# A change to a kernel

A Trainium2 kernel in raw Bass. Each change is traced through the code before it is run; then its result is given, and at the end why.

## The inputs

From the reference program:

~~~python
kernel_name = 'mk_xattn_ffn_d1_seqx_r4_57d4df'
~~~

The reference program's inputs, by name, type and shape:

~~~text
x: float32 [16, 112, 256]
ctx_1024: float32 [16, 375, 256]
mask_BxS2_ik0: int32 [16, 375]
L0_xattn_Wq: float32 [256, 256]
L0_xattn_bq: float32 [256]
L0_xattn_Wk: float32 [256, 256]
L0_xattn_bk: float32 [256]
L0_xattn_Wv: float32 [256, 256]
L0_xattn_bv: float32 [256]
L0_xattn_Wo: float32 [256, 256]
L0_xattn_bo: float32 [256]
L0_ffn_router_w: float32 [256, 8]
L0_ffn_w1: float32 [8, 256, 512]
L0_ffn_w2: float32 [8, 512, 256]
~~~

## The kernel

This version passes the check below. Parts that the changes do not touch are left out, as marked.

~~~python
from contextlib import ExitStack
import concourse.bass as bass
from concourse import mybir
F32 = mybir.dt.float32
F32R = mybir.dt.float32r
I32 = mybir.dt.int32
ALU = mybir.AluOpType
ACT = mybir.ActivationFunctionType
AX = mybir.AxisListType
P = 128
B, S, D = 16, 112, 256
C = 375
CP = C + 1
H, DK = 16, 16
E, F = 8, 512
KD = D // P
KF = F // P
KT = 3
CT = C // KT
PAIRS = H // 2
QUADS = H // 4
T = B * S
NT = T // P
GB = 4
NG = B // GB
SG = GB * S
# ... lines 27 to 31 left out
NEG = -1.0e9
NEG_HI = -1000079360.0
NEG_LO = NEG - NEG_HI
LN_EPS = 1e-5
GATE_EPS = 1e-9
# ... lines 37 to 53 stand in the diff
                     router_w, w1, w2, out):
    ctx = ExitStack()
    with ctx:
        def sem(name):
            return ctx.enter_context(nc.semaphore(name))
        base = (nc.sbuf_base + 63) // 64 * 64
        cursor = {"at": base, "top": base}
        def sb(name, shape, dt=F32):
            size = 4
            for n in shape[1:]:
                size *= n
            off = cursor["at"]
            cursor["at"] += (size + 63) // 64 * 64
            cursor["top"] = max(cursor["top"], cursor["at"])
            return nc.alloc_sbuf_tensor_at(name, shape, dt, offset=off)
        ident = sb("ident", [P, P])
        th = sb("attn_t_hi", [P, KD, T], F32R)
        tl = sb("attn_t_lo", [P, KD, T], F32R)
        wh = sb("attn_w_hi", [P, 4, KD, D], F32R)
        wl = sb("attn_w_lo", [P, 4, KD, D], F32R)
# ... lines 74 to 83 stand in the diff
        rstd = sb("rstd", [P, B])
# ... lines 85 to 100 left out
        c_raw = [sb(f"ctx_raw{p}", [P, KD, CP]) for p in range(2)]
        ch = [sb(f"ctx_hi{p}", [P, KD, CP], F32R) for p in range(2)]
# ... lines 103 to 127 stand in the diff
        hf = [sb(f"h_f32{p}", [P, KF, TG]) for p in range(2)]
# ... lines 129 to 137 left out
        both = sb("both_experts", [P, NT + 1, E], F32R)
# ... lines 139 to 149 left out
        earlier = sb("earlier", [P, P], F32R)
# ... lines 151 to 163 left out
        w_raw = w_raw0, (sb("w1_raw1", [P, KD, F]), sb("w2_raw1", [P, KF, D]))
# ... lines 165 to 181 stand in the diff
        zeros_set, const_set, ident_set, filled = (sem(n) for n in (
            "zeros_set", "const_set", "ident_set", "filled"))
        wh_ready, wl_ready, rw_ready = (sem(n) for n in (
# ... lines 185 to 198 stand in the diff
            "ot_ready", "ott_done", "rsum_ready", "an_ready", "at_done"))
        th_ready, tl_ready = (sem(n) for n in (
            "th_ready", "tl_ready"))
        stats_ready, mom_ready, std_ready, rstd_ready, xn_ready = (sem(n) for n in (
            "stats_ready", "mom_ready", "std_ready", "rstd_ready", "xn_ready"))
        xt_done, xh_ready, xl_ready = (sem(n) for n in (
            "xt_done", "xh_ready", "xl_ready"))
        qproj_done, qf_ready, qh_ready, ql_ready = (sem(n) for n in (
# ... lines 207 to 229 left out
        def early(b, n):
            return isinstance(b.n, int) and b.n < n
        def has(b):
            return not isinstance(b.n, int) or 0 <= b.n < B
# ... lines 234 to 238 left out
        def _(sp):
# ... lines 240 to 246 left out
            def load_keep(b):
                if not early(b, 2):
# ... lines 249 to 295 stand in the diff
            def load_weight(n, w):
                sp.dma_start(wraw[n], w.rearrange("k p n -> p k n")).then_inc(aw_in[n], 16)
            def write_queries(g):
                sp.wait_ge(qh_ready, g + 1)
# ... lines 300 to 306 stand in the diff
            load_weight(0, wk_t)
            sp.wait_ge(zeros_set, 1)
            load_ctx(first)
# ... lines 310 to 355 stand in the diff
            sp.wait_ge(tri_set, 1)
# ... lines 357 to 403 left out
        def _(pool):
# ... lines 405 to 414 left out
            def ctx_low(b):
                pool.wait_ge(ch_ready, b.n + 1)
                pool.tensor_tensor(cl[b.par][:, :, :], c_raw[b.par][:, :, :], ch[b.par][:, :, :].bitcast(F32),
                                   ALU.subtract).then_inc(cl_ready, 1)
            def key_low(b):
# ... lines 420 to 436 stand in the diff
                if g >= 2:
# ... lines 438 to 447 stand in the diff
                    what, value = fills[n]
                    pool.memset(what.bitcast(F32), value).then_inc(filled, 1)
                    pool.wait_ge(filled, n + 1)
# ... lines 451 to 483 stand in the diff
            pool.memset(both[:, NT, :].bitcast(F32), 0.0)
            pool.memset(zeros[:, :], 0.0).then_inc(tri_set, 1)
            pool.wait_ge(tri_set, 1)
# ... lines 487 to 493 stand in the diff
                                   bo_b[:, :].rearrange("p (a n) -> p a n", a=1).to_broadcast([P, 2, D]),
                                   ALU.add).then_inc(xb_ready, 1)
# ... lines 496 to 526 left out
        def _(act):
# ... lines 528 to 530 left out
            def ctx_high(b):
                act.wait_ge(ctx_in[b.par], 32 * (b.turn + 1))
                if early(b, 2):
                    act.wait_ge(zeros_set, 1)
                else:
                    act.wait_ge(vproj_done, 2 * (b.n - 1))
                act.copy(ch[b.par][:, :, :], c_raw[b.par][:, :, :]).then_inc(ch_ready, 1)
            def key_high(b):
# ... lines 539 to 550 stand in the diff
                    act.wait_ge(pv_done, QUADS * b.n + j - 1)
                act.activation(pf[j % 2][:, :, :], ps[0:CT, BK_ST:BK_ST + KT, 0:4 * S], ACT.Exp).then_inc(pf_ready, 1)
            def out_copy(b):
                act.wait_ge(pv_done, QUADS * (b.n + 1))
                if not early(b, 1):
                    act.wait_ge(ott_done, b.n)
                act.copy(ot[:, :], ps[:, BK_OUT, 0:QUADS * S]).then_inc(ot_ready, 1)
# ... lines 558 to 564 left out
            def x_high(g):
# ... lines 566 to 568 left out
                act.copy(xh[g % 2][:, :, :], ps[:, 0:2, 0:SG]).then_inc(xh_ready, 1)
            def q_high(g):
                act.wait_ge(qf_ready, 2 * (g + 1))
                if g >= 2:
                    act.wait_ge(q_written[g % 2], 96)
                act.copy(qh[g % 2][:, :, :], qf[:, :, :]).then_inc(qh_ready, 1)
            first = Batch(0, 0)
# ... lines 576 to 581 stand in the diff
            key_high(first)
            x_std(1)
            ctx_high(second)
# ... lines 585 to 590 stand in the diff
            x_high(2)
            x_std(3)
            q_high(2)
# ... lines 594 to 624 stand in the diff
                if g >= 2:
# ... lines 626 to 639 left out
            def silu(t):
# ... lines 641 to 644 left out
                src = ps[:, 2 * t.par:2 * t.par + 2, :].rearrange("p a (b n) -> p (a b) n", b=2)
# ... lines 646 to 679 left out
        def _(dve):
            def attn_weight_low(n):
# ... lines 682 to 741 stand in the diff
# ... lines 742 to 762 left out
            def queries(g):
                for t in range(KD):
# ... lines 765 to 767 left out
                    dve.tensor_scalar(qf[:, t, :], ps[:, (2, BK_OUT)[t], 0:SG], bq_c[:, t:t + 1], DK ** -0.5,
                                      ALU.add, ALU.mult).then_inc(qf_ready, 1)
            second, third = first.after(1), first.after(2)
# ... lines 771 to 778 stand in the diff
            normalise_x(1)
# ... lines 780 to 791 stand in the diff
# ... lines 792 to 794 left out
# ... lines 795 to 802 stand in the diff
                .then_inc(rw_ready, 1)
# ... lines 804 to 826 stand in the diff
# ... lines 827 to 829 left out
            def residual(g):
                dve.wait_ge(oproj_done, g + 1)
                dve.wait_ge(xb_ready, g + 1)
                dve.tensor_tensor(x2[:, 2 * g:2 * g + 2, :], ps[:, g, :].rearrange("p (n d) -> p n d", n=2),
                                  x2[:, 2 * g:2 * g + 2, :], ALU.add).then_inc(resid_added, 1)
# ... lines 835 to 867 left out
            logits, shifted, expd, picked, rest, t0, t1, second, cw = gates
# ... lines 869 to 1005 left out
        def _(pe):
# ... lines 1007 to 1025 left out
            def project_values(b, k3):
                if k3 == 0:
                    if early(b, 1):
                        pe.wait_ge(kf_ready, 2)
                    elif has(b.after(1)):
                        pe.wait_ge(kf_ready, 2 * (b.n + 2))
                    else:
                        pe.wait_ge(an_ready, b.n - 2)
                m = slice(k3 * CT, (k3 + 1) * CT)
                last = product(ps[0:CT, BK_KV + k3 // 2, D * (k3 % 2):D * (k3 % 2) + D],
                               [(c[b.par][:, k, m], w[:, 2, k, :]) for k in range(KD)
# ... lines 1037 to 1068 stand in the diff
                if j == 0:
                    pe.wait_ge(vx_ready, 2 * (b.n + 1))
                    if not early(b, 1):
                        pe.wait_ge(ot_ready, b.n)
# ... lines 1073 to 1079 stand in the diff
                pe.wait_ge(ot_ready, b.n + 1)
                if has(b.after(2)):
                    pe.wait_ge(vx_ready, 2 * (b.n + 3))
                else:
                    pe.wait_ge(an_ready, b.n)
                for j in range(QUADS):
                    last = pe.transpose(ps[0:S, BK_KV + 1, P * j:P * (j + 1)], ot[:, S * j:S * (j + 1)], ident[:, :])
                last.then_inc(ott_done, 1)
# ... lines 1088 to 1094 stand in the diff
            def turn(b):
                after, before = b.after(1), b.after(-1)
                def heads(*numbers):
                    if has(after):
                        head_scores(after, numbers)
                def scores(j):
                    if has(b):
                        quad_scores(b, j)
                def outputs(of, j):
                    if has(of):
                        quad_outputs(of, j)
                def values(k3):
                    if has(after):
                        project_values(after, k3)
                heads(0, 1)
                values(0)
                heads(2)
                outputs(before, 2)
                heads(3, 4)
                scores(0)
                heads(5)
                values(1)
                heads(6)
                outputs(before, 3)
                heads(7, 8)
                scores(1)
                heads(9)
                values(2)
                heads(10)
                outputs(b, 0)
                heads(11, 12)
                scores(2)
                heads(13)
                if has(before):
                    out_transpose(before)
                heads(14, 15)
# ... lines 1131 to 1141 stand in the diff
# ... lines 1142 to 1171 left out
            for t in range(KD):
# ... lines 1173 to 1179 stand in the diff
            project_queries(3)
            head_scores(first, range(8, H))
# ... lines 1182 to 1195 stand in the diff
                    m = slice((2 * g + a) * P, (2 * g + a + 1) * P)
# ... lines 1197 to 1264 left out
            def step(t):
# ... lines 1266 to 1268 left out
                    rows_transpose(t.after(1))
# ... lines 1270 to 1277 stand in the diff
            for g in range(NTG):
# ... lines 1279 to 1294 left out
def kernel(x, ctx_1024, mask_BxS2_ik0, L0_xattn_Wq, L0_xattn_bq, L0_xattn_Wk, L0_xattn_bk, L0_xattn_Wv,
           L0_xattn_bv, L0_xattn_Wo, L0_xattn_bo, L0_ffn_router_w, L0_ffn_w1, L0_ffn_w2):
    import numpy as np
    import concourse.bacc as bacc
# ... lines 1299 to 1317 stand in the diff
        "w2": np.ascontiguousarray(np.asarray(L0_ffn_w2)).reshape(E, KF, P, D),
    }
    nc = bacc.Bacc("TRN2", target_bir_lowering=False, num_devices=1)
    args = [nc.dram_tensor(n, a.shape, mybir.dt.from_np(a.dtype), kind="ExternalInput").ap()
            for n, a in arrays.items()]
    args.append(nc.dram_tensor("out", (NT, P, D), F32, kind="ExternalOutput").ap())
# ... lines 1324 to 1326 left out
~~~

## The check

Each version is built for the chip and then run in the instruction-level simulator with its race detector on. The run must end, and the outputs must be finite and agree with the reference within bounds. A version can fail by a data race, a semaphore race, a deadlock, NaN or inf, wrong values, a read of memory that it has not written, or a refusal by the build. The simulator fills memory that was never written with NaN and refuses most reads of bytes that still belong to an earlier tile.

## Change 1, to the kernel above

~~~diff
--- before.py
+++ after.py
@@ -37,17 +37,18 @@
 PARTS = 3
 HALF = H // 2
 R_MASK, R_MAX, ROWS = 96, 98, 100
+RINGS = 3
 VC = 32
 MAGIC = 0x5f3759df
 BK_ST, BK_MAX, BK_KV, BK_OUT = 0, 3, 5, 7
 BK_AT = BK_MAX + 1
 BK_T, BK_LT, BK_L, BK_RANK, BK_Y = 6, 5, 4, 6, 4
 N_FILLS = 8
-LOOPS = (B - 6) // 2
 class Batch:
     def __init__(self, i, off):
         self.i, self.off = i, off
         self.par, self.turn, self.n = off % 2, i + off // 2, 2 * i + off
+        self.ring, self.lap = off % RINGS, off // RINGS
     def after(self, k):
         return Batch(self.i, self.off + k)
 def xattn_moe_kernel(nc, x_rows, x_tiles, ctx_t, mask, wq_t, wk_t, wv_t, wo_t, bq, bk, bv, bo,
@@ -74,10 +75,10 @@
         rw_raw = sb("router_raw", [P, KD, E])
         rwh = sb("router_hi", [P, KD, E], F32R)
         rwl = sb("router_lo", [P, KD, E], F32R)
-        bv_b = sb("bv_b", [P, D])
         bo_b = sb("bo_b", [P, D])
         bq_c = sb("bq_c", [P, KD])
         bk_c = sb("bk_c", [P, KD])
+        bv_c = sb("bv_c", [P, KD])
         stats = sb("stats", [P, B, 6])
         moments = sb("moments", [P, B, 2])
         std = sb("std", [P, B])
@@ -103,25 +104,32 @@
         cl = [sb(f"ctx_lo{p}", [P, KD, CP], F32R) for p in range(2)]
         keep = [sb(f"keep{p}", [P, CP]) for p in range(2)]
         m_all = sb("mask_all", [B, CP], I32)
-        m_rows = sb("mask_rows", [B, 3, CP], F32R)
+        m_rows = sb("mask_rows", [B, 4, CP], F32R)
+        masked = sb("masked", [B, CP])
         keep_all = sb("keep_all", [B, CP])
         kf = sb("k_f32", [P, KD, CP])
         kh = sb("k_hi", [P, KD, CP], F32R)
         kl = sb("k_lo", [P, KD, CP], F32R)
-        ks = [sb(f"k_stack{p}", [P, PAIRS, CP], F32R) for p in range(2)]
-        qs = [sb(f"q_stack{p}", [P, PAIRS, 2 * S], F32R) for p in range(2)]
+        ks = [sb(f"k_stack{p}", [P, HALF, CP], F32R) for p in range(RINGS - 1)]
+        qs = [sb(f"q_stack{p}", [P, HALF, 2 * S], F32R) for p in range(RINGS - 1)]
         vx = [sb(f"v_wide{p}", [CT, KT, H, VC]) for p in range(2)]
         pf = [sb(f"probs{p}", [CT, KT, 4 * S]) for p in range(2)]
         ot = sb("out_t", [P, QUADS * S])
         neg_max = sb("neg_max", [S, H])
-        mx_h = sb("max_hi", [H, S], F32R)
-        mx_l = sb("max_lo", [H, S], F32R)
+        mx_q = sb("max_cols", [S, 2, H], F32R)
+        mx = sb("max_rows", [2 * H, S], F32R)
         rsum = sb("rsum", [S, H])
         ah = sb("attn_rows", [S, D])
+        xr_at = cursor["at"]
         xr = sb("x_rows_sb", [S, B, D])
         qh = [sb(f"q_hi{p}", [P, KD, SG], F32R) for p in range(2)]
         ql = [sb(f"q_lo{p}", [P, KD, SG], F32R) for p in range(2)]
         qf = sb("q_f32", [P, KD, SG])
+        queries_end, cursor["at"] = cursor["at"], xr_at
+        ks.append(sb(f"k_stack{RINGS - 1}", [P, HALF, CP], F32R))
+        qs.append(sb(f"q_stack{RINGS - 1}", [P, HALF, 2 * S], F32R))
+        assert cursor["at"] <= xr_at + 4 * (B * D + KD * SG), "the last ring lies where x and the first q_hi were"
+        cursor["at"] = queries_end
         cursor["at"] = attn_start
         x2 = sb("x2", [P, NT, D])
         assert cursor["at"] <= attn_start + 6 * KD * CP * 4, "x2 lies where the context's parts were"
@@ -165,17 +173,16 @@
         w1h, w1l, w2h, w2l = zip(expert_even, expert_buffers(1))
         assert cursor["top"] <= nc.sbuf_usable_end, (cursor, nc.sbuf_usable_end)
         ps = ctx.enter_context(nc.psum_tensor("ps", [P, 8, 512], F32))
-        k_scratch = [nc.dram_tensor(f"k_scratch{p}", [KD, H // KD, PARTS, DK, CP], F32).ap() for p in range(2)]
-        mask_scratch = nc.dram_tensor("mask_scratch", [B, 2, CP], F32).ap()
+        mask_scratch = nc.dram_tensor("mask_scratch", [B, 4, CP], F32).ap()
         keep_scratch = nc.dram_tensor("keep_scratch", [B, CP], F32).ap()
-        q_scratch = nc.dram_tensor("q_scratch", [KD, H // KD, PARTS, DK, T], F32).ap()
+        q_scratch = nc.dram_tensor("q_scratch", [KD, PARTS, P, T], F32).ap()
         sorted_x = nc.dram_tensor("sorted_x", [STEPS * TG, D], F32).ap()
         sorted_y = nc.dram_tensor("sorted_y", [STEPS * TG, D], F32).ap()
         aw_in = [sem(f"aw_in{n}") for n in range(4)]
         ctx_in = [sem(f"ctx_in{p}") for p in range(2)]
-        k_written = [sem(f"k_written{p}") for p in range(2)]
-        stacked = [[sem(f"stacked{p}_{f}") for f in range(2)] for p in range(2)]
-        mx_stacked = [sem(f"mx_stacked{p}") for p in range(2)]
+        k_stacked = [sem(f"k_stacked{p}") for p in range(RINGS)]
+        q_stacked = [sem(f"q_stacked{p}") for p in range(RINGS)]
+        mx_stacked = [sem(f"mx_stacked{p}") for p in range(RINGS)]
         q_written = [sem(f"q_written{p}") for p in range(2)]
         bias_in, vo_bias_in, xr_first_in, xr_rest_in, x2_in, rw_in = (sem(n) for n in (
             "bias_in", "vo_bias_in", "xr_first_in", "xr_rest_in", "x2_in", "rw_in"))
@@ -185,14 +192,14 @@
             "wh_ready", "wl_ready", "rw_ready"))
         ch_ready, cl_ready = (sem(n) for n in ("ch_ready", "cl_ready"))
         keep_in = [sem(f"keep_in{p}") for p in range(2)]
-        mask_in, mask_pad, mask_rows_ready, mask_written = (sem(n) for n in (
-            "mask_in", "mask_pad", "mask_rows_ready", "mask_written"))
+        mask_in, mask_pad, masked_set, mask_rows_ready, mask_written = (sem(n) for n in (
+            "mask_in", "mask_pad", "masked_set", "mask_rows_ready", "mask_written"))
         kproj_done, kf_ready, kh_ready, kl_ready = (sem(n) for n in (
             "kproj_done", "kf_ready", "kh_ready", "kl_ready"))
         vproj_done, vx_ready = (sem(n) for n in (
             "vproj_done", "vx_ready"))
-        smax_done, max_read, maxt_done, mx_ready = (sem(n) for n in (
-            "smax_done", "max_read", "maxt_done", "mx_ready"))
+        smax_done, max_read, max_split, maxt_done, mx_ready = (sem(n) for n in (
+            "smax_done", "max_read", "max_split", "maxt_done", "mx_ready"))
         st_done, pf_ready, pv_done = (sem(n) for n in (
             "st_done", "pf_ready", "pv_done"))
         ot_ready, ott_done, rsum_ready, an_ready, at_done = (sem(n) for n in (
@@ -249,47 +256,41 @@
                     sp.wait_ge(kf_ready, KD * (b.n - 1))
                 sp.dma_start(keep[b.par][:, :], keep_scratch[bass.ds(b.n, 1), :].to_broadcast([P, CP]))\
                     .then_inc(keep_in[b.par], 16)
-            def write_keys(b):
-                sp.wait_ge(kh_ready, b.n + 1)
+            def stack_queries(b):
+                if not early(b, RINGS):
+                    sp.wait_ge(st_done, QUADS * (b.n - RINGS + 1))
+                if b.n >= RINGS - 1:
+                    sp.wait_ge(filled, N_FILLS)
+                for a in range(2):
+                    row = PARTS * DK * a
+                    sp.dma_start(qs[b.ring][row:row + PARTS * DK, :, S * a:S * (a + 1)].bitcast(F32),
+                                 q_scratch[a, :, :, S * b.n:S * (b.n + 1)]
+                                 .rearrange("c (d q) n -> (c d) q n", q=HALF)).then_inc(q_stacked[b.ring], 16)
+                sp.dma_start(ks[b.ring][R_MASK:ROWS, :, :].bitcast(F32),
+                             mask_scratch[b.n:b.n + 1, :, :].rearrange("a p n -> p a n")
+                             .to_broadcast([4, HALF, CP])).then_inc(q_stacked[b.ring], 16)
+            def stack_keys(b):
                 for c, src in enumerate((kh, kh, kl)):
-                    if src is kl:
-                        sp.wait_ge(kl_ready, b.n + 1)
-                    for t in range(KD):
-                        sp.dma_start(k_scratch[b.par][t, :, c, :, :], src[:, t, :].bitcast(F32))\
-                            .then_inc(k_written[b.par], 16)
-            def stack_half(b, f):
-                if not early(b, 2):
-                    sp.wait_ge(st_done, QUADS * (b.n - 2) + 2 * (f + 1))
-                sp.wait_ge(k_written[b.par], 96 * (b.turn + 1))
-                pairs = slice(f * PAIRS // 2, (f + 1) * PAIRS // 2)
-                sp.dma_start(ks[b.par][0:R_MASK, pairs, :].bitcast(F32),
-                             k_scratch[b.par][f].rearrange("(q a) c d n -> (a c d) q n", a=2))\
-                    .then_inc(stacked[b.par][f], 16)
-                for a in range(2):
-                    sp.dma_start(qs[b.par][48 * a:48 * a + 48, pairs, S * a:S * a + S].bitcast(F32),
-                                 q_scratch[f, :, :, :, bass.ds(S * b.n, S)]
-                                 .rearrange("(q a) c d n -> a (c d) q n", a=2)[a])\
-                        .then_inc(stacked[b.par][f], 16)
-                sp.dma_start(ks[b.par][R_MASK:R_MASK + 2, pairs, :].bitcast(F32),
-                             mask_scratch[bass.ds(b.n, 1), :, :].rearrange("a p n -> p a n")
-                             .to_broadcast([2, PAIRS // 2, CP])).then_inc(stacked[b.par][f], 16)
+                    if c != 1:
+                        sp.wait_ge((kh_ready, kl_ready)[c // 2], b.n + 1)
+                    for a in range(2):
+                        row = DK * (PARTS * a + c)
+                        sp.dma_start(ks[b.ring][row:row + DK, :, :].bitcast(F32), src[:, a, :].bitcast(F32))\
+                            .then_inc(k_stacked[b.ring], 16)
             def stack_max(b):
-                sp.wait_ge(mx_ready, 2 * (b.n + 1))
-                for r, src in ((0, mx_h), (1, mx_l)):
-                    sp.dma_start(qs[b.par][R_MAX + r:R_MAX + r + 1, :, :].bitcast(F32)
-                                 .rearrange("p q (a n) -> p (q a) n", a=2),
-                                 src[:, :].bitcast(F32)).then_inc(mx_stacked[b.par], 16)
+                sp.wait_ge(mx_ready, b.n + 1)
+                sp.dma_start(qs[b.ring][R_MAX:ROWS, :, :].bitcast(F32)
+                             .rearrange("p q (a n) -> p (q a) n", a=2), mx[:, :].bitcast(F32))\
+                    .then_inc(mx_stacked[b.ring], 16)
             def turn(b):
+                if has(b.after(2)):
+                    stack_queries(b.after(2))
+                    stack_keys(b.after(2))
                 if has(b.after(4)):
                     load_ctx(b.after(4))
                     load_keep(b.after(4))
-                if has(b.after(2)):
-                    write_keys(b.after(2))
-                    stack_half(b.after(2), 0)
                 if has(b.after(1)):
                     stack_max(b.after(1))
-                if has(b.after(2)):
-                    stack_half(b.after(2), 1)
             first = Batch(0, 0)
             def load_rows(group, done):
                 sp.dma_start(xr[:, group, :], x_rows[group].rearrange("b s d -> s b d")).then_inc(done, 16)
@@ -300,7 +301,7 @@
                 sp.wait_ge(ql_ready, g + 1)
                 for c, src in enumerate((qh, ql, qh)):
                     for t in range(KD):
-                        sp.dma_start(q_scratch[t, :, c, :, SG * g:SG * g + SG],
+                        sp.dma_start(q_scratch[t, c, :, SG * g:SG * g + SG],
                                      src[g % 2][:, t, :].bitcast(F32)).then_inc(q_written[g % 2], 16)
             second = first.after(1)
             sp.dma_start(m_all[:, 0:C], mask).then_inc(mask_in, 16)
@@ -310,46 +311,39 @@
             load_rows(slice(0, GB), xr_first_in)
             sp.dma_start(bk_c[:, :], bk).then_inc(bias_in, 16)
             sp.dma_start(bq_c[:, :], bq).then_inc(bias_in, 16)
+            sp.dma_start(bv_c[:, :], bv).then_inc(bias_in, 16)
             load_weight(1, wq_t)
-            sp.wait_ge(mask_rows_ready, 4)
+            sp.wait_ge(mask_rows_ready, 1)
             sp.dma_start(keep_scratch, keep_all[:, :]).then_inc(mask_written, 16)
-            sp.dma_start(mask_scratch, m_rows[:, 0:2, :].bitcast(F32)).then_inc(mask_written, 16)
+            sp.dma_start(mask_scratch, m_rows[:, :, :].bitcast(F32)).then_inc(mask_written, 16)
             load_rows(slice(GB, B), xr_rest_in)
             sp.wait_ge(mask_written, 32)
             load_keep(first)
             load_keep(second)
             load_weight(2, wv_t)
-            sp.dma_start(bv_b[:, :], bv.to_broadcast([P, D])).then_inc(vo_bias_in, 16)
             load_ctx(second)
             load_weight(3, wo_t)
             sp.dma_start(bo_b[:, :], bo.to_broadcast([P, D])).then_inc(vo_bias_in, 16)
             sp.dma_start(rw_raw[:, :, :], router_w.rearrange("k p n -> p k n")).then_inc(rw_in, 16)
-            write_keys(first)
+            stack_keys(first)
             write_queries(0)
             sp.wait_ge(q_written[0], 96)
-            sp.wait_ge(filled, 3)
-            for f in range(2):
-                stack_half(first, f)
+            sp.wait_ge(filled, 2)
+            stack_queries(first)
             load_ctx(first.after(2))
             load_keep(first.after(2))
-            write_keys(second)
+            stack_keys(second)
             write_queries(1)
             load_ctx(first.after(3))
             load_keep(first.after(3))
-            sp.wait_ge(filled, N_FILLS)
+            sp.wait_ge(filled, 6)
+            stack_queries(second)
             write_queries(2)
             write_queries(3)
-            stack_half(second, 0)
             stack_max(first)
-            stack_half(second, 1)
             for p in range(2):
                 sp.wait_ge(q_written[p], 96 * NG // 2)
-            turn(first)
-            turn(first.after(1))
-            with sp.Fori(0, LOOPS) as i:
-                for off in (2, 3):
-                    turn(Batch(i, off))
-            for b in range(2 + 2 * LOOPS, B):
+            for b in range(B):
                 turn(Batch(0, b))
             sp.wait_ge(vproj_done, 2 * B)
             sp.dma_start(x2[:, :, :], x_tiles.rearrange("n p d -> p n d")).then_inc(x2_in, 16)
@@ -420,17 +414,18 @@
                 pool.wait_ge(kh_ready, b.n + 1)
                 if not early(b, 1):
                     before = b.after(-1)
-                    pool.wait_ge(k_written[before.par], 96 * (before.turn + 1))
+                    pool.wait_ge(k_stacked[before.ring], 96 * (before.lap + 1))
                 pool.tensor_tensor(kl[:, :, :], kf[:, :, :], kh[:, :, :].bitcast(F32), ALU.subtract)\
                     .then_inc(kl_ready, 1)
             def mask_rows():
                 pool.wait_ge(mask_in, 16)
                 pool.wait_ge(mask_pad, 1)
-                for r, value in enumerate((NEG_HI, NEG_LO, -1.0)):
-                    pool.tensor_scalar(m_rows[:, r, :], m_all[:, :], 0.0, value, ALU.is_equal, ALU.mult)\
-                        .then_inc(mask_rows_ready, 1)
-                pool.wait_ge(mask_rows_ready, 3)
-                pool.tensor_scalar(keep_all[:, :], m_rows[:, 2, :].bitcast(F32), 1.0, None, ALU.add)\
+                pool.tensor_scalar(masked[:, :], m_all[:, :], 0.0, None, ALU.is_equal).then_inc(masked_set, 1)
+                pool.memset(m_rows[:, 2:4, :].bitcast(F32), 1.0)
+                pool.wait_ge(masked_set, 1)
+                for r, value in enumerate((NEG_HI, NEG_LO)):
+                    pool.tensor_scalar(m_rows[:, r, :], masked[:, :], value, None, ALU.mult)
+                pool.tensor_scalar(keep_all[:, :], masked[:, :], -1.0, 1.0, ALU.mult, ALU.add)\
                     .then_inc(mask_rows_ready, 1)
             def query_low(g):
                 pool.wait_ge(qh_ready, g + 1)
@@ -438,10 +433,9 @@
                     pool.wait_ge(q_written[g % 2], 96)
                 pool.tensor_tensor(ql[g % 2][:, :, :], qf[:, :, :], qh[g % 2][:, :, :].bitcast(F32), ALU.subtract)\
                     .then_inc(ql_ready, 1)
-            fills = [(ks[0][R_MASK:ROWS, :, :], 1.0), (qs[0][0:R_MASK, :, :], 0.0), (qs[0][R_MASK:ROWS, :, :], 1.0),
-                     (vx[0][:, :, :, DK:VC], 1.0),
-                     (ks[1][R_MASK:ROWS, :, :], 1.0), (qs[1][0:R_MASK, :, :], 0.0), (qs[1][R_MASK:ROWS, :, :], 1.0),
-                     (vx[1][:, :, :, DK:VC], 1.0)]
+            fills = [(qs[0][0:R_MASK, :, :], 0.0), (qs[0][R_MASK:ROWS, :, :], 1.0), (vx[0][:, :, :, DK:VC], 1.0),
+                     (qs[1][0:R_MASK, :, :], 0.0), (qs[1][R_MASK:ROWS, :, :], 1.0), (vx[1][:, :, :, DK:VC], 1.0),
+                     (qs[2][0:R_MASK, :, :], 0.0), (qs[2][R_MASK:ROWS, :, :], 1.0)]
             assert len(fills) == N_FILLS
             def fill(numbers):
                 for n in numbers:
@@ -451,33 +445,30 @@
             first = Batch(0, 0)
             second = first.after(1)
             mask_rows()
-            fill(range(0, 2))
             ctx_low(first)
             pool.wait_ge(cl_ready, 1)
-            fill(range(2, 4))
+            fill(range(0, 2))
             key_low(first)
             ctx_low(second)
             query_low(0)
             pool.wait_ge(ql_ready, 1)
-            fill(range(4, N_FILLS))
+            fill(range(2, 6))
             key_low(second)
             query_low(1)
             query_low(2)
             ctx_low(first.after(2))
             query_low(3)
+            for p in range(2):
+                pool.wait_ge(q_written[p], 96 * NG // 2)
+            fill(range(6, N_FILLS))
             def turn(b):
                 if has(b.after(2)):
                     key_low(b.after(2))
                 if has(b.after(3)):
                     ctx_low(b.after(3))
-            turn(first)
-            turn(first.after(1))
-            with pool.Fori(0, LOOPS) as i:
-                for off in (2, 3):
-                    turn(Batch(i, off))
-            for b in range(2 + 2 * LOOPS, B + 1):
+            for b in range(B + 1):
                 turn(Batch(0, b))
-            pool.wait_ge(tl_ready, B)
+            pool.wait_ge(tl_ready, KD * B)
             pool.memset(rph[:, :, :].bitcast(F32), 0.0)
             pool.memset(rpl[:, :, :].bitcast(F32), 0.0).then_inc(pads_set, 1)
             pool.memset(ones[:, :].bitcast(F32), 1.0)
@@ -487,7 +478,7 @@
             pool.affine_select(out=earlier[:, :], in_=ones[:, :].bitcast(F32), compare_op=ALU.is_gt, fill=0.0, base=0,
                                pattern=[[1, P]], channel_multiplier=-1).then_inc(tri_set, 1)
             pool.wait_ge(x2_in, 16)
-            pool.wait_ge(vo_bias_in, 32)
+            pool.wait_ge(vo_bias_in, 16)
             for g in range(NTG):
                 pair = slice(2 * g, 2 * g + 2)
                 pool.tensor_tensor(x2[:, pair, :], x2[:, pair, :],
@@ -539,12 +530,25 @@
                 act.wait_ge(kf_ready, 2 * (b.n + 1))
                 if not early(b, 1):
                     before = b.after(-1)
-                    act.wait_ge(k_written[before.par], 96 * (before.turn + 1))
+                    act.wait_ge(k_stacked[before.ring], 96 * (before.lap + 1))
                 act.copy(kh[:, :, :], kf[:, :, :]).then_inc(kh_ready, 1)
+            def values(b, last):
+                v = vx[b.par][:, :, :, 0:DK]
+                if not last:
+                    if not early(b, 2):
+                        act.wait_ge(pv_done, QUADS * (b.n - 1))
+                    act.wait_ge(vproj_done, 2 * b.n + 1)
+                    act.copy(v[:, 0:2, :, :], ps[0:CT, BK_KV, :].rearrange("p (k h d) -> p k h d", k=2, h=H))\
+                        .then_inc(vx_ready, 1)
+                else:
+                    act.wait_ge(vproj_done, 2 * b.n + 2)
+                    act.copy(v[:, 2, :, :], ps[0:CT, BK_KV + 1, 0:D].rearrange("p (h d) -> p h d", h=H))\
+                        .then_inc(vx_ready, 1)
             def attn_high(b):
                 act.wait_ge(at_done, b.n + 1)
-                act.copy(th[:, :, bass.ds(S * b.n, S)],
-                         ps[:, BK_AT, 0:KD * S].rearrange("p (k n) -> p k n", k=KD)).then_inc(th_ready, 1)
+                for k in range(KD):
+                    act.activation(th[:, k, S * b.n:S * (b.n + 1)], ps[:, BK_AT, S * k:S * (k + 1)], ACT.Identity,
+                                   bias=bv_c[:, k:k + 1]).then_inc(th_ready, 1)
             def exps(b, j):
                 act.wait_ge(st_done, QUADS * b.n + j + 1)
                 if not (early(b, 1) and j < 2):
@@ -576,6 +580,7 @@
             second = first.after(1)
             attn_weight(0)
             ctx_high(first)
+            act.wait_ge(bias_in, 48)
             x_std(0)
             attn_weight(1)
             x_high(0)
@@ -585,6 +590,8 @@
             attn_weight(2)
             q_high(0)
             x_high(1)
+            values(first, False)
+            values(first, True)
             x_std(2)
             key_high(second)
             q_high(1)
@@ -594,31 +601,33 @@
             x_high(3)
             ctx_high(first.after(2))
             q_high(3)
+            key_high(first.after(2))
             attn_weight(3)
             act.wait_ge(rw_in, 16)
             act.copy(rwh[:, :, :], rw_raw[:, :, :]).then_inc(rw_ready, 1)
             def turn(b):
+                after, before = b.after(1), b.after(-1)
+                if has(b.after(2)) and b.n:
+                    key_high(b.after(2))
                 if has(b):
                     exps(b, 0)
-                if has(b.after(-1)):
-                    out_copy(b.after(-1))
-                if has(b.after(2)):
-                    key_high(b.after(2))
+                if has(after):
+                    values(after, False)
+                if has(before):
+                    out_copy(before)
                 if has(b):
                     exps(b, 1)
+                if has(after):
+                    values(after, True)
+                if has(b):
+                    exps(b, 2)
                 if has(b.after(3)):
                     ctx_high(b.after(3))
+                if has(before):
+                    attn_high(before)
                 if has(b):
-                    exps(b, 2)
                     exps(b, 3)
-                if has(b.after(-1)):
-                    attn_high(b.after(-1))
-            turn(first)
-            turn(first.after(1))
-            with act.Fori(0, LOOPS) as i:
-                for off in (2, 3):
-                    turn(Batch(i, off))
-            for b in range(2 + 2 * LOOPS, B + 1):
+            for b in range(B + 1):
                 turn(Batch(0, b))
             def flat_high(g):
                 act.wait_ge(ft_done, g + 1)
@@ -682,60 +691,53 @@
                 dve.wait_ge(wh_ready, n + 1)
                 dve.tensor_tensor(wl[:, n, :, :], wraw[n], wh[:, n, :, :].bitcast(F32), ALU.subtract)\
                     .then_inc(wl_ready, 1)
-            def keys(b):
-                dve.wait_ge(keep_in[b.par], 16 * (b.turn + 1))
-                for t in range(KD):
-                    dve.wait_ge(kproj_done, 2 * b.n + t + 1)
-                    if t == 0 and not early(b, 1):
+            def keys(b, t):
+                if t == 0:
+                    dve.wait_ge(keep_in[b.par], 16 * (b.turn + 1))
+                    if not early(b, 1):
                         dve.wait_ge(kl_ready, b.n)
-                    dve.scalar_tensor_tensor(out=kf[:, t, :], in0=ps[:, BK_KV + t, 0:CP], scalar=bk_c[:, t:t + 1],
-                                             in1=keep[b.par][:, :], op0=ALU.add, op1=ALU.mult)\
-                        .then_inc(kf_ready, 1)
-            def values(b, last):
-                v = vx[b.par][:, :, :, 0:DK]
-                bias = bv_b[0:CT, :].rearrange("p (a h d) -> p a h d", a=1, h=H).to_broadcast([CT, 2, H, DK])
-                if not last:
-                    if not early(b, 2):
-                        dve.wait_ge(pv_done, QUADS * (b.n - 1))
-                    dve.wait_ge(vproj_done, 2 * b.n + 1)
-                    dve.tensor_tensor(v[:, 0:2, :, :],
-                                      ps[0:CT, BK_KV, :].rearrange("p (k h d) -> p k h d", k=2, h=H), bias, ALU.add)\
-                        .then_inc(vx_ready, 1)
-                else:
-                    dve.wait_ge(vproj_done, 2 * b.n + 2)
-                    dve.tensor_tensor(v[:, 2, :, :], ps[0:CT, BK_KV + 1, 0:D].rearrange("p (h d) -> p h d", h=H),
-                                      bias[:, 0, :, :], ALU.add).then_inc(vx_ready, 1)
+                dve.wait_ge(kproj_done, 2 * b.n + t + 1)
+                dve.scalar_tensor_tensor(out=kf[:, t, :], in0=ps[:, BK_KV + t, 0:CP], scalar=bk_c[:, t:t + 1],
+                                         in1=keep[b.par][:, :], op0=ALU.add, op1=ALU.mult).then_inc(kf_ready, 1)
             def attn_low(b):
-                dve.wait_ge(th_ready, b.n + 1)
-                col = bass.ds(S * b.n, S)
-                dve.tensor_tensor(tl[:, :, col], ps[:, BK_AT, 0:KD * S].rearrange("p (k n) -> p k n", k=KD),
-                                  th[:, :, col].bitcast(F32), ALU.subtract).then_inc(tl_ready, 1)
+                for k in range(KD):
+                    dve.wait_ge(th_ready, KD * b.n + k + 1)
+                    col = slice(S * b.n, S * (b.n + 1))
+                    dve.scalar_tensor_tensor(out=tl[:, k, col], in0=ps[:, BK_AT, S * k:S * (k + 1)],
+                                             scalar=bv_c[:, k:k + 1], in1=th[:, k, col].bitcast(F32),
+                                             op0=ALU.add, op1=ALU.subtract).then_inc(tl_ready, 1)
+            def maxima(b, turns):
+                for s in turns:
+                    dve.wait_ge(smax_done, H * b.n + s + 1)
+                    if s == 0 and not early(b, 1):
+                        dve.wait_ge(max_split, 2 * b.n)
+                    dve.tensor_reduce(neg_max[:, s:s + 1], ps[0:S, BK_MAX + s % 2, 0:CP], AX.X, ALU.max,
+                                      negate=True).then_inc(max_read, 1)
+            def split_max(b):
+                dve.wait_ge(max_read, H * (b.n + 1))
+                if not early(b, 1):
+                    dve.wait_ge(maxt_done, b.n)
+                dve.tensor_copy(mx_q[:, 0, :], neg_max[:, :]).then_inc(max_split, 1)
+                dve.wait_ge(max_split, 2 * b.n + 1)
+                dve.tensor_tensor(mx_q[:, 1, :], neg_max[:, :], mx_q[:, 0, :].bitcast(F32), ALU.subtract)\
+                    .then_inc(max_split, 1)
             def max_rows(b):
                 dve.wait_ge(maxt_done, b.n + 1)
                 if not early(b, 1):
                     before = b.after(-1)
-                    dve.wait_ge(mx_stacked[before.par], 32 * (before.turn + 1))
-                dve.tensor_copy(mx_h[:, :], ps[0:H, BK_MAX, 0:S]).then_inc(mx_ready, 1)
-                dve.wait_ge(mx_ready, 2 * b.n + 1)
-                dve.tensor_tensor(mx_l[:, :], ps[0:H, BK_MAX, 0:S], mx_h[:, :].bitcast(F32), ALU.subtract)\
-                    .then_inc(mx_ready, 1)
-            def maxima(b, heads):
-                for h in heads:
-                    dve.wait_ge(smax_done, H * b.n + h + 1)
-                    if h == 0 and not early(b, 1):
-                        dve.wait_ge(maxt_done, b.n)
-                    dve.tensor_reduce(neg_max[:, h:h + 1], ps[0:S, BK_MAX + h % 2, 0:CP], AX.X, ALU.max,
-                                      negate=True).then_inc(max_read, 1)
+                    dve.wait_ge(mx_stacked[before.ring], 16 * (before.lap + 1))
+                dve.tensor_copy(mx[:, :], ps[0:2 * H, BK_MAX, 0:S]).then_inc(mx_ready, 1)
             def normalise(b):
                 dve.wait_ge(ott_done, b.n + 1)
-                o = ps[0:S, BK_KV + 1, :].rearrange("p (h d) -> p h d", h=H)
-                dve.reciprocal(rsum[:, :], o[:, :, DK]).then_inc(rsum_ready, 1)
+                o = ps[0:S, BK_KV + 1, :].rearrange("p (q a d) -> p q a d", q=HALF, a=2)
+                r = rsum[:, :].rearrange("p (q a) -> p q a", a=2)
+                dve.reciprocal(r, o[:, :, :, DK]).then_inc(rsum_ready, 1)
                 dve.wait_ge(rsum_ready, b.n + 1)
                 if not early(b, 1):
                     dve.wait_ge(at_done, b.n)
-                dve.tensor_tensor(ah[:, :].rearrange("p (h d) -> p h d", h=H), o[:, :, 0:DK],
-                                  rsum[:, :].rearrange("p (h a) -> p h a", a=1).to_broadcast([S, H, DK]), ALU.mult)\
-                    .then_inc(an_ready, 1)
+                dve.tensor_tensor(ah[:, :].rearrange("p (a q d) -> p q a d", a=2, q=HALF), o[:, :, :, 0:DK],
+                                  rsum[:, :].rearrange("p (q a b) -> p q a b", a=2, b=1)
+                                  .to_broadcast([S, HALF, 2, DK]), ALU.mult).then_inc(an_ready, 1)
             first = Batch(0, 0)
             for e in range(E):
                 last = dve.memset(pos[:, :, e:e + 1], float(E - e))
@@ -771,8 +773,9 @@
             attn_weight_low(0)
             x_stats(0)
             normalise_x(0)
-            dve.wait_ge(bias_in, 32)
-            keys(first)
+            dve.wait_ge(bias_in, 48)
+            keys(first, 0)
+            keys(first, 1)
             attn_weight_low(1)
             x_low(0)
             x_stats(1)
@@ -780,12 +783,10 @@
             queries(0)
             attn_weight_low(2)
             x_low(1)
-            dve.wait_ge(vo_bias_in, 32)
-            values(first, False)
-            values(first, True)
             x_stats(2)
             normalise_x(2)
-            keys(second)
+            keys(second, 0)
+            keys(second, 1)
             queries(1)
             x_low(2)
             maxima(first, range(0, 8))
@@ -795,8 +796,10 @@
             x_low(3)
             queries(3)
             maxima(first, range(8, H))
+            split_max(first)
             max_rows(first)
-            keys(third)
+            keys(third, 0)
+            keys(third, 1)
             attn_weight_low(3)
             dve.wait_ge(rw_ready, 1)
             dve.tensor_tensor(rwl[:, :, :], rw_raw[:, :, :], rwh[:, :, :].bitcast(F32), ALU.subtract)\
@@ -804,23 +807,19 @@
             def turn(b):
                 after, before = b.after(1), b.after(-1)
                 if has(after):
-                    maxima(after, range(0, 6))
-                    values(after, False)
-                    maxima(after, range(6, 11))
-                    values(after, True)
-                    maxima(after, range(11, H))
-                    max_rows(after)
+                    maxima(after, range(H))
+                    split_max(after)
                 if has(before):
                     normalise(before)
+                if has(after):
+                    max_rows(after)
+                if has(b.after(3)):
+                    keys(b.after(3), 0)
+                if has(before):
                     attn_low(before)
                 if has(b.after(3)):
-                    keys(b.after(3))
-            turn(first)
-            turn(first.after(1))
-            with dve.Fori(0, LOOPS) as i:
-                for off in (2, 3):
-                    turn(Batch(i, off))
-            for b in range(2 + 2 * LOOPS, B + 1):
+                    keys(b.after(3), 1)
+            for b in range(B + 1):
                 turn(Batch(0, b))
             n_steps = [0]
             def step(ins):
@@ -1037,32 +1036,34 @@
                                 for w, c in ((wh, ch), (wh, cl), (wl, ch))])
                 if k3 != 0:
                     last.then_inc(vproj_done, 1)
-            def head_scores(b, heads):
-                for h in heads:
-                    if h % HALF == 0:
-                        pe.wait_ge(stacked[b.par][h // HALF], 64 * (b.turn + 1))
-                    if h >= 2:
-                        pe.wait_ge(max_read, H * b.n + h - 1)
-                    elif h == 0 and not early(b, 1):
-                        pe.wait_ge(mx_ready, 2 * b.n)
-                    elif h == 1 and not early(b, 3):
-                        pe.wait_ge(tl_ready, b.n - 2)
-                    pe.matmul(ps[0:S, BK_MAX + h % 2, 0:CP],
-                              qs[b.par][0:R_MAX, h // 2, S * (h % 2):S * (h % 2) + S],
-                              ks[b.par][0:R_MAX, h // 2, :], start=True, stop=True).then_inc(smax_done, 1)
+            def head_scores(b, turns):
+                for s in turns:
+                    if s == 0:
+                        pe.wait_ge(q_stacked[b.ring], 48 * (b.lap + 1))
+                        pe.wait_ge(k_stacked[b.ring], 96 * (b.lap + 1))
+                    if s >= 2:
+                        pe.wait_ge(max_read, H * b.n + s - 1)
+                    elif s == 0 and not early(b, 1):
+                        pe.wait_ge(mx_ready, b.n)
+                    elif s == 1 and not early(b, 3):
+                        pe.wait_ge(tl_ready, KD * (b.n - 2))
+                    a, q = s % 2, s // 2
+                    pe.matmul(ps[0:S, BK_MAX + a, 0:CP], qs[b.ring][0:R_MAX, q, S * a:S * (a + 1)],
+                              ks[b.ring][0:R_MAX, q, :], start=True, stop=True).then_inc(smax_done, 1)
             def max_transpose(b):
-                pe.wait_ge(max_read, H * (b.n + 1))
-                pe.transpose(ps[0:H, BK_MAX, 0:S], neg_max[:, :], ident[0:S, 0:S]).then_inc(maxt_done, 1)
+                pe.wait_ge(max_split, 2 * (b.n + 1))
+                pe.transpose(ps[0:2 * H, BK_MAX, 0:S], mx_q[:, :, :].rearrange("p r h -> p (r h)").bitcast(F32),
+                             ident[0:S, 0:S]).then_inc(maxt_done, 1)
             def quad_scores(b, j):
                 if j == 0:
-                    pe.wait_ge(mx_stacked[b.par], 32 * (b.turn + 1))
+                    pe.wait_ge(mx_stacked[b.ring], 16 * (b.lap + 1))
                 if not (early(b, 1) and j < 1):
                     pe.wait_ge(pf_ready, QUADS * b.n + j)
                 for k3 in range(KT):
                     for q in range(2):
                         last = pe.matmul(ps[0:CT, BK_ST + k3, 2 * S * q:2 * S * (q + 1)],
-                                         ks[b.par][0:ROWS, 2 * j + q, k3 * CT:(k3 + 1) * CT],
-                                         qs[b.par][0:ROWS, 2 * j + q, :], start=True, stop=True)
+                                         ks[b.ring][0:ROWS, 2 * j + q, k3 * CT:(k3 + 1) * CT],
+                                         qs[b.ring][0:ROWS, 2 * j + q, :], start=True, stop=True)
                 last.then_inc(st_done, 1)
             def quad_outputs(b, j):
                 pe.wait_ge(pf_ready, QUADS * b.n + j + 1)
@@ -1073,7 +1074,7 @@
                 for k3 in range(KT):
                     for i in range(4):
                         last = pe.matmul(ps[VC * i:VC * (i + 1), BK_OUT, S * j:S * (j + 1)],
-                                         vx[b.par][:, k3, 4 * j + i, :], pf[j % 2][:, k3, S * i:S * (i + 1)],
+                                         vx[b.par][:, k3, 2 * j + i // 2 + HALF * (i % 2), :], pf[j % 2][:, k3, S * i:S * (i + 1)],
                                          start=k3 == 0, stop=k3 == KT - 1, tile_position=(0, VC * i))
                 last.then_inc(pv_done, 1)
             def out_transpose(b):
@@ -1088,7 +1089,7 @@
             def attn_transpose(b):
                 pe.wait_ge(an_ready, b.n + 1)
                 if not has(b.after(2)):
-                    pe.wait_ge(tl_ready, b.n)
+                    pe.wait_ge(tl_ready, KD * b.n)
                 for k in range(KD):
                     last = pe.transpose(ps[:, BK_AT, S * k:S * (k + 1)], ah[:, k * P:(k + 1) * P], ident[0:S, 0:S])
                 last.then_inc(at_done, 1)
@@ -1131,11 +1132,11 @@
                 outputs(b, 1)
                 if has(after):
                     max_transpose(after)
-                scores(3)
                 if has(b.after(3)):
                     project_keys(b.after(3), 0)
                 if has(before):
                     attn_transpose(before)
+                scores(3)
                 if has(b.after(3)):
                     project_keys(b.after(3), 1)
             first = Batch(0, 0)
@@ -1173,7 +1174,7 @@
                 project_keys(first.after(1), t)
             project_queries(1)
             x_transpose(2)
-            pe.wait_ge(filled, 3)
+            pe.wait_ge(filled, 6)
             head_scores(first, range(0, 8))
             project_queries(2)
             x_transpose(3)
@@ -1182,14 +1183,8 @@
             max_transpose(first)
             for t in range(KD):
                 project_keys(first.after(2), t)
-            pe.wait_ge(filled, N_FILLS)
             pe.wait_ge(qf_ready, KD * NG)
-            turn(first)
-            turn(first.after(1))
-            with pe.Fori(0, LOOPS) as i:
-                for off in (2, 3):
-                    turn(Batch(i, off))
-            for b in range(2 + 2 * LOOPS, B + 1):
+            for b in range(B + 1):
                 turn(Batch(0, b))
             def project_output(g):
                 for a in range(2):
@@ -1270,8 +1265,8 @@
                 if is_step(t.after(-1)):
                     expert_out(t.after(-1))
             pe.wait_ge(wl_ready, 4)
-            pe.wait_ge(th_ready, B)
-            pe.wait_ge(tl_ready, B)
+            pe.wait_ge(th_ready, KD * B)
+            pe.wait_ge(tl_ready, KD * B)
             for g in range(NTG):
                 project_output(g)
             pe.wait_ge(padded, 2)
@@ -1299,19 +1294,24 @@
     from concourse.bass_utils import run_bass_kernel_spmd
     def halves(w):
         return np.ascontiguousarray(np.asarray(w)).reshape(KD, P, -1)
+    def by_dim(w):
+        w = np.asarray(w)
+        return np.ascontiguousarray(w.reshape(w.shape[0], KD, HALF, DK).swapaxes(2, 3)).reshape(w.shape)
+    def columns(v):
+        return np.ascontiguousarray(v.reshape(KD, P).T)
     x = np.asarray(x)
     arrays = {
         "x_rows": x,
         "x_tiles": x.reshape(NT, P, D),
         "ctx_t": np.ascontiguousarray(np.asarray(ctx_1024).transpose(2, 0, 1)).reshape(KD, P, B, C),
         "mask": np.asarray(mask_BxS2_ik0),
-        "wq_t": halves(np.asarray(L0_xattn_Wq).T),
-        "wk_t": halves(np.asarray(L0_xattn_Wk).T),
+        "wq_t": halves(by_dim(np.asarray(L0_xattn_Wq).T)),
+        "wk_t": halves(by_dim(np.asarray(L0_xattn_Wk).T)),
         "wv_t": halves(np.asarray(L0_xattn_Wv).T),
         "wo_t": halves(np.asarray(L0_xattn_Wo).T),
-        "bq": np.ascontiguousarray(np.asarray(L0_xattn_bq).reshape(KD, P).T),
-        "bk": np.ascontiguousarray(np.asarray(L0_xattn_bk).reshape(KD, P).T),
-        "bv": np.asarray(L0_xattn_bv).reshape(1, D),
+        "bq": columns(by_dim(np.asarray(L0_xattn_bq).reshape(1, D))),
+        "bk": columns(by_dim(np.asarray(L0_xattn_bk).reshape(1, D))),
+        "bv": columns(np.asarray(L0_xattn_bv)),
         "bo": np.asarray(L0_xattn_bo).reshape(1, D),
         "router_w": halves(L0_ffn_router_w),
         "w1": np.ascontiguousarray(np.asarray(L0_ffn_w1)).reshape(E, KD, P, F),
~~~

### Trace

**Step 1. Inventory of the diff.**
- `RINGS = 3`; `Batch` gains `ring`, `lap`; `LOOPS` goes and all turns unroll.
- `bv_b` becomes `bv_c`. `m_rows` grows to 4 rows; `masked`, `mx_q`, `mx` are new.
- `ks[2]`, `qs[2]` overlay `xr` and `qh[0]`.
- `k_scratch` goes; `q_scratch` and `mask_scratch` are reshaped.
- `k_stacked`, `q_stacked`, `max_split`, `masked_set` are new.
- SP: `stack_queries`, `stack_keys`, one-DMA `stack_max`, new order.
- Pool: new mask rows, fills and waits.
- ACT: takes `values`; `attn_high` adds the bias per k; order changes.
- DVE: `keys(b, t)`, split maxima before the transpose, `attn_low` per k, new head order.
- PE: new ring waits, head order, `scores(3)` later.
- Host: `by_dim`, `columns`.

**Step 2. Does the third ring fit its overlay?** `xr` is 16384 bytes and `qh[0]` 3584, together 19968. `ks[2]` is 8·376·4 = 12032 and `qs[2]` is 8·224·4 = 7168, together 19200. The assert holds. Total SBUF use cannot be formed because many allocations are left out.

**Step 3. Is the overlay free when written?** Pool waits `q_written[p] >= 192` for both p before `fill(range(6, N_FILLS))`. Those DMAs depend on qh and ql of groups 2 and 3, which depend on the projection and transposes of x. SP makes the same wait before its turns, and `stack_queries(2)` also waits `filled >= 8`. The old bytes have no remaining reader.

**Step 4. Layout of keys and queries.** `by_dim` puts feature d·8+q of tile a at head 8a+q. `q_scratch[a]` has c stride 128·T and d stride 8·T with 16 d values, so `(c d)` merges evenly. Its rows are 48a+16c+d. `stack_keys` writes `row = DK * (PARTS * a + c)`, 16 partitions by 8 pairs, from 128 source partitions in order d·8+q. The rows agree. Parts (qh, ql, qh) meet (kh, kh, kl). Unequal DMA shapes with equal counts are what the passing max copy, [1,16,112] from [16,112], already used.

**Step 5. Mask and maximum rows.** `ks` rows 96..99 come from NEG_HI, NEG_LO, 1, 1. `qs` rows 96..97 stay 1, and 98..99 take `mx`. `masked` is guarded by `masked_set`. `mask_rows_ready` is raised by the last Pool operation, after the writes of `m_rows` on the same queue. `mx_q` flattened as (r h) gives 32 rows; the DMA orders them r, then 2q+a, which is turn s. The signs match `negate=True`.

**Step 6. Head order in the output.** For quad j, score column i = 2q+a is head 2j + i//2 + 8(i%2), exactly the new `vx` index. The transpose gives (q a d) with d = 32, and `ah` is written as (a q d), restoring natural order. Wv and Wo remain natural. The bias added after normalisation equals the old bias on V, since weights sum to one. `bv_c` is loaded before `bias_in` reaches 48, and ACT and DVE wait for 48.

**Step 7. Ring reuse and counts.** Keys give 6·16 = 96 and queries 3·16 = 48 per lap. At SP turn 1, `stack_queries(3)` waits `st_done >= 4`: batch 0 has finished. At turn 13, batch 15 waits 52: batch 12 has finished. Batch n+4 cannot increment a ring before PE has passed batch n+1's wait. No mixed increment meets a wait. `stack_max` has one DMA, 16, matching `mx_stacked`.

**Step 8. `kh`, `kl`, `kf` reuse.** `key_high(n+2)` waits `k_stacked` of n+1, which includes kl and hence Pool's read of kh. `keys(n+3, 0)` waits `kl_ready >= n+3`, so key_low(n+2) has read kf. These links are ordered.

**Step 9. Values moved to ACT: can PE overwrite bank 5 or 6 early?** The old DVE order made `max_read` imply the values reads. In turn 0, `outputs(b, 1)` waits `pf_ready >= 2`, so exps 1 is done, and ACT issues `values(after, False)` before it. Thus bank 5 is read before `project_keys(3, 0)`. `scores(3)` now precedes `project_keys(3, 1)` and waits `pf_ready >= 3`; exps 2 follows `values(after, True)`. Bank 6 closes. In later turns `out_transpose` waits `vx_ready`. At turn 14, `out_transpose(12)` in turn 13 waited for 30, which covers batch 14. The prologue's values(first) against project_keys(second) depends on omitted PE lines.

**Step 10. Deadlock, middle turn n.** PE's first scores lead to exps 0, then ACT copies values and `ot`. `out_transpose(before)` needs `vx_ready` 2(n+2), after exps 1, available before scores 2. DVE finishes maxima, splits, normalises, then `max_rows`. PE's max transpose needs only the split. ACT's ctx_high(n+3) needs `vproj_done` 2(n+2), already issued, and feeds `project_keys(n+3, 0)`. The attention transpose then frees attn_high and exps 3. DVE keys 0, attn_low, keys 1 match PE order. In the prologue, key_high(2) needs keys(third) and SP's stack_keys(second), both independent of attn_weight(3). At turn 16 only `before` remains. No cycle appears.

**Step 11. Maxima buffers.** Maxima(b) waits `max_split >= 2b` before rewriting `neg_max`; `split_max` waits `maxt_done >= b`; the low part waits for the high part. PE's head 0 waits `mx_ready >= b`, freeing bank 3. For bank 4, head 1 of batch b waits `tl_ready >= 2(b-2)`, meaning attn_low(b-3) is done.

**Step 12. Bank 4 readers.** ACT raises `th_ready` after k = 0, then reads k = 1, while DVE may read k = 0 from the same bank. Both are reads at disjoint columns. The Trainium skill's PSUM page says that simultaneous reads of one bank and quadrant by ACT and DVE collide on hardware. No printed line separates them. There is no conflicting data value: each `tl` piece waits for its own `th` piece, and PE overwrites only after `tl_ready`. Whether the check reports a read against a read is not shown.

**Step 13. Legality.** DVE and ACT patterns have at most three free dimensions. ACT reads PSUM and writes SBUF; Pool touches only SBUF. The transpose output is 32 partitions by 112.

**Step 14. Weighing.** Layouts, counts and waits agree. The riskiest new write is PE over banks 5 and 6, closed in turn 0 by `pe.wait_ge(pf_ready, ...)` with ACT's order and in later turns by the `vx_ready` wait of `out_transpose`. The remaining doubt is the shared read of bank 4, then hidden prologue waits and space. The forecast is a pass, with the bank conflict as main rival.

Verdict before the run: it passes the check (chance of passing: 66 in 100).

### Result

The version failed with a data race.

~~~text
PsumBankConflict: PSUM bank conflict (core 0): DVE READ(ps) and the earlier Activation READ(ps) both use PSUM bank 4, partitions 0-31, and nothing orders them: the earlier instruction is Activation instruction #42 and engine DVE is only synchronized with Activation instructions through #41.
Prior Instruction I-1309 : ACT Activation out=[dt.float32r@attn_t_hi_50_set+1792:[[3584, 128], [1, 112]]] in=[dt.float32@ps_set+2160:[[4096, 128], [1, 112]], dt.float32@bv_c_60_set+1:[[2, 128], [1, 1]], 1, 0] func=ActivationFunctionType.Identity  update:S[th_ready]++1
Current Instruction I-2146 : DVE TensorScalarPtr wait:S[th_ready]>=1 out=[dt.float32r@attn_t_lo_51_set:[[3584, 128], [1, 112]]] in=[dt.float32@ps_set+2048:[[4096, 128], [1, 112]], dt.float32@bv_c_60_set:[[2, 128], [1, 1]], dt.float32@attn_t_hi_50_set:[[3584, 128], [1, 112]]] op0=AluOpType.add reverse0=False op1=AluOpType.subtract reverse1=False apply_transpose=False is_tensor_scalar_addr=False is_scalar_tensor_tensor=True is_tensor_tensor_scan=False negate_second_output=False  update:S[tl_ready]++1
~~~

## Trying a fix

Step 12 found it: `th_ready` reaches 1 after Activation #41, which releases I-2146 while I-1309, #42, may still read bank 4. A repair must hold both `attn_low` reads until the batch's second copy has ended; raising their one wait does so.

~~~diff
--- before.py
+++ after.py
@@ -702,5 +702,5 @@
             def attn_low(b):
                 for k in range(KD):
-                    dve.wait_ge(th_ready, KD * b.n + k + 1)
+                    dve.wait_ge(th_ready, KD * (b.n + 1))
                     col = slice(S * b.n, S * (b.n + 1))
                     dve.scalar_tensor_tensor(out=tl[:, k, col], in0=ps[:, BK_AT, S * k:S * (k + 1)],
~~~

The wait for `KD * (b.n + 1)` covers both ACT reads of the batch, and ACT reads bank 4 again only after the next `at_done`, which PE raises later. ACT issues both copies without needing DVE between them, so no cycle is added. No count or space changes. The remaining risk is a second fault hidden behind this one: a left-out line that uses the old counts of `th_ready` or `tl_ready`, or another bank shared since `values` moved. Chance of passing: 82 in 100.

The patched version passed the check.

The pass confirms that the bank 4 overlap is gone and that no fault the check can find was hidden behind it; the patched version was not run on a chip. The patch cures the fault, and at k = 1 the wait is what it was. It gives up DVE's k = 0 read beside ACT's k = 1 copy, the overlap that was the fault. Holding both reads is not the only repair, although the text before the run says that a repair must do so: ACT's second copy could instead wait for DVE's first read. One increment on `attn_high`'s last activation, with the counts of `th_ready` adjusted, should also do. Neither was run.

## Why change 1 failed

The rule is in the Trainium skill's PSUM page: two engines must not access one bank and quadrant at once, reads against reads included, whichever columns they touch. Before the change, one ACT copy read both halves and raised `th_ready` once, and DVE's single read waited for it.

A chip would be harmed whenever the reads overlap: the page reports `PSUM_COLLISION`, status 1004 and mostly wrong read data.

The trace in hindsight. Step 12 found the exact pair and even recalled the rule, then set it aside. It argued "There is no conflicting data value" and left open "Whether the check reports a read against a read is not shown". The first claim speaks only of data dependences and does not make the pair safe, since colliding readers can get wrong data with no writer present.

Step 14 then wrote that "Layouts, counts and waits agree", which is false of the wait in `attn_low`. It named PE over banks 5 and 6 as the riskiest new write, called it closed, and kept bank 4 as the main rival to a pass. An unordered read pair in one bank should have decided the forecast. The patched version passed once that pair was ordered, so the check found nothing in the trace's other doubts, the hidden prologue waits and the space.

To carry over. When one PSUM access is split into several with an increment each, check that each access of another engine to that bank and quadrant is ordered, before or after, against every piece there, not only the piece whose data it uses; reads against reads count.
